# A change to a kernel

A Trainium2 kernel in raw Bass. Each change is traced through the code before it is run; then its result is given, and at the end why.

## The inputs

From the reference program:

~~~python
kernel_name = 'mk_seq_postln_d1_jaxref_r8_6734e9'
~~~

The reference program's inputs, by name, type and shape:

~~~text
L0_attn_x: float32 [8, 256, 128]
L0_attn_Wq: float32 [128, 128]
L0_attn_bq: float32 [128]
L0_attn_Wk: float32 [128, 8]
L0_attn_bk: float32 [8]
L0_attn_Wv: float32 [128, 8]
L0_attn_bv: float32 [8]
L0_attn_Wo: float32 [128, 128]
L0_attn_bo: float32 [128]
L0_ffn_g1: float32 [128]
L0_ffn_g2: float32 [128]
L0_ffn_wq: float32 [128, 1024]
L0_ffn_wk: float32 [128, 256]
L0_ffn_wv: float32 [128, 256]
L0_ffn_wo: float32 [1024, 128]
L0_ffn_router_w: float32 [128, 8]
L0_ffn_router_b: float32 [8]
L0_ffn_w1: float32 [8, 128, 256]
L0_ffn_w2: float32 [8, 128, 256]
L0_ffn_w3: float32 [8, 256, 128]
~~~

## The kernel

This version passes the check below. Parts that the changes do not touch are left out, as marked.

~~~python
from contextlib import ExitStack
import numpy as np
import concourse.bass as bass
from concourse import mybir
F32 = mybir.dt.float32
F32R = mybir.dt.float32r
BF16 = mybir.dt.bfloat16
ALU = mybir.AluOpType
ACT = mybir.ActivationFunctionType
AX = mybir.AxisListType
P = 128
NB, T, C = 8, 256, 128
NT = T // P
NTILES = NB * NT
H = 16
DA = C // H
DB = 64
HKV = 4
G = H // HKV
E, HID = 8, 256
CAP = NB * T // E
# ... lines 22 to 35 stand in the diff
BLOCKS = {DIAG0: (0, 0), OFF: (0, 1), DIAG1: (1, 1)}
CHUNKS = [(DIAG0, 0), (DIAG0, 1), (OFF, 0), (DIAG1, 0), (OFF, 1), (DIAG1, 1)]
KINDS_A = [DIAG0, OFF, DIAG1]
CHUNKS_A = [(kind, half) for kind in KINDS_A for half in range(2)]
NCH = len(CHUNKS)
ORDER = [("TA", "tv0"), ("TA", "tv1"), ("MA", "am0"), ("MA", "am1"), ("MB", "bm0"), ("MB", "bm1"),
# ... lines 42 to 48 left out
         ("PA", "qkv"), ("TB", "xfT"), ("SA", "av0"), ("PB", "r00"), ("PB", "r01"), ("PB", "r02"), ("TB", "lg"),
         ("PB", "r10"), ("PB", "r11"), ("PB", "r12"), ("SA", "av1"),
# ... lines 51 to 59 stand in the diff
    def __init__(self, banks):
        self.banks, self.at = banks, {}
        for step in range(FIRST, NB):
            for stage, name in ORDER:
# ... lines 64 to 79 stand in the diff
        return self.at[step, name] % self.banks
    def full(self, step, name):
# ... lines 82 to 84 left out
RING = Ring(4)
# ... lines 86 to 96 left out
    sb = np.concatenate([-np.sin(ang), np.sin(ang)], -1)
# ... lines 98 to 103 left out
    before = np.tile(np.tri(E, k=-1, dtype=np.float32).reshape(1, -1), (P, 1))
# ... lines 105 to 116 left out
CF_ID, CF_ROT, CF_IOTA, CF_DOWN, CF_ONES = 0, P, P + ROT, P + ROT + E, P + ROT + 2 * E
# ... lines 118 to 125 left out
E_A, E_B = len(CHUNKS_A), len(CHUNKS)
RG = P // 4
NROW = 3 * DA
# ... lines 129 to 132 left out
def build(nc, x, Wq, bq, Wk, bk, Wv, bv, Wo, bo, g1, g2, wq, wk, wv, wo, router_w, router_b,
          w1, w2, w3, cf, cb, out):
    with ExitStack() as ctx:
        inv_dram = nc.dram_tensor("inv_dram", (2 * H, P), F32, kind="Internal").ap()
        xs_dram = nc.dram_tensor("xs_dram", (ROWS + NB * T, C), F32, kind="Internal").ap()
        ys_dram = [nc.dram_tensor(f"ys_dram{i}", (P * n + 1, C), F32, kind="Internal").ap()
                   for i, n in enumerate(COUNT)]
        def rows(dram, lo, hi):
            return dram[P * lo:P * hi, :].rearrange("(t p) c -> p t c", p=P)
        def sb(name, shape, dt=F32):
            return ctx.enter_context(nc.sbuf_tensor(name, shape, dt))
        def psum(name, shape):
            return ctx.enter_context(nc.psum_tensor(name, shape, F32))
        def sem(name):
            return ctx.enter_context(nc.semaphore(name))
        ps_st = psum("ps_st", [P, 2, 2, 512])
        ps_r = psum("ps_r", [P, RING.banks, 512])
# ... lines 150 to 157 left out
        down = cft[:, CF_DOWN:CF_DOWN + E]
        spare = cft[:, CF_SPARE:CF_SPARE + NTILES]
        full_tiles = cft[:, CF_FULL:CF_FULL + 4]
        before = cft[:, CF_BEFORE:CF_BEFORE + E * E].rearrange("p (e f) -> p e f", e=E)
# ... lines 162 to 181 left out
        xf_all = x_all
# ... lines 183 to 194 left out
        pt = sb("pt", [P, 4, H, P])
# ... lines 196 to 210 left out
        vb = [sb(f"vb{u}", [P, NT, HKV, DB]) for u in range(2)]
        pvb = [sb(f"pvb{u}", [P, HKV // 2, NT, 512]) for u in range(2)]
        smb = sb("smb", [P, NT, 512])
# ... lines 214 to 226 left out
        ysb = flat_q[:, COUNT[0] * C:COUNT[0] * C + 4 * C].rearrange("p (a t c) -> p a t c", a=2, c=C)
# ... lines 228 to 234 left out
        oT = sb("oT", [P, HKV // 2, NT, G, P])
# ... lines 236 to 240 left out
        xf = sb("xf", [P, NT, C])
        xfT = sb("xfT", [P, T])
# ... lines 243 to 259 left out
        chosen = sb("chosen", [P, NTILES, E], BF16)
        over = late[:, 832:832 + 4 * E].rearrange("p (e j) -> p e j", e=E)
        pref = late[:, 864:864 + E * E].rearrange("p (e f) -> p e f", e=E)
        ended = late[:, 928:928 + COUNT[0] * E]
# ... lines 264 to 269 stand in the diff
        carrier = sb("carrier", [P, 1])
        map_in, share_in, keep_in = sem("map_in"), sem("share_in"), sem("keep_in")
        ch_in = sem("ch_in")
# ... lines 273 to 275 left out
        prod_e = sem("prod_e")
        hid_in = sem("hid_in")
# ... lines 278 to 284 stand in the diff
        wb_in = sem("wb_in")
        w12_in, w3_in = sem("w12_in"), sem("w3_in")
# ... lines 287 to 291 left out
        free = [sem(f"free{b}") for b in range(RING.banks)]
        sc_a, sc_b = sem("sc_a"), sem("sc_b")
        probs_a, probs_b = sem("probs_a"), sem("probs_b")
# ... lines 295 to 307 left out
        b_dma = sem("b_dma")
        inv_in = sem("inv_in")
        oT_in = sem("oT_in")
# ... lines 311 to 315 left out
        z_in = sem("z_in")
# ... lines 317 to 330 left out
        def emptied(eng, s, name):
            eng.wait_ge(free[RING.bank(s, name)], RING.freed(s, name) + 1)
# ... lines 333 to 337 left out
        def _(sp):
# ... lines 339 to 356 left out
            def divisors(s):
# ... lines 358 to 360 left out
                for b in range(2):
                    nc.sync.dma_start(oT[DB * b:DB * (b + 1)].rearrange("p k t g c -> p (k t g c)"),
                                      inv_dram[H * b:H * (b + 1), :].rearrange("(o h) c -> o (h c)", o=1)
                                      .broadcast_to([DB, H * P])) \
                        .then_inc(b_dma, 16)
            def row_of_max_a(s, t):
                emptied(sp, s, f"nm{t}")
                rows = qta[NROW::RG, :, P * t:P * (t + 1)]
                nc.sync.dma_start(rows.bitcast(F32), nega[t][:, :].bitcast(F32)).then_inc(r_dma[t], 16)
            for s in range(FIRST, NB):
                on = stages(s)
                if s + AHEAD["TA"] == NB:
                    sp.wait_ge(x1_in, NB)
# ... lines 374 to 391 left out
            sp.wait_ge(oT_in, 1 + NB - 1)
            nc.sync.dma_start(w3s, w3.rearrange("e (k p) c -> p e k c", p=P)).then_inc(w3_in, 16)
# ... lines 394 to 406 stand in the diff
                                  z_all[:, lo:hi, :]).then_inc(out_dma, 16)
            sp.wait_ge(out_dma, 16 * len(FINAL))
        @block.gpsimd
        def _(pool):
# ... lines 411 to 413 left out
            nc.gpsimd.memset(oT[:, 0, 0, 0, 0:1], 0.0).then_inc(oT_in, 1)
# ... lines 415 to 421 left out
            for u in range(2):
                ins = nc.gpsimd.memset(va[u][:, :, DA:DA + 1], 1.0)
            ins.then_inc(prep, 1)
            pool.wait_ge(c_in, C_IN)
            nc.gpsimd.tensor_copy(nrow[:, :, :].rearrange("p h (t c) -> p (h t) c", t=NT),
                                  kmask.unsqueeze(1).broadcast_to([P, H * NT, P])).then_inc(prep, 1)
# ... lines 428 to 440 left out
            def add_rotary(s, t):
                for i in range(3):
                    emptied(pool, s, f"p{t}{i}")
                    w = 512 if i < 2 else HKV * DB
                    part = qkr[:, t, 512 * i:512 * i + w]
                    nc.gpsimd.tensor_tensor(part, part, prod[:, (3 * t + i) % 2, 0:w], ALU.add).then_inc(add_in, 1)
            def scatter(i, lo, hi, src):
                pool.wait_ge(sc_in, i + 1)
                pool.wait_ge(z_dma, 48)
                for k in range(lo, hi):
                    nc.gpsimd.indirect_dma_start(xs_dram[:, :], bass.IndirectOffsetOnAxis(sidx[:, k:k + 1], 0),
                                                 src[:, k - lo, :], None).then_inc(sc_dma, 16)
            def keep_inputs(lo, hi, src):
                for k in range(lo, hi):
                    ins = nc.gpsimd.tensor_tensor(src[:, k - lo, :], src[:, k - lo, :],
                                                  wx[:, k:k + 1].broadcast_to([P, C]), ALU.mult)
                ins.then_inc(keep_in, 1)
            def gather(k, i, f):
                nc.gpsimd.indirect_dma_start(yg[i][:, k - PASSES[i][0], :], None, ys_dram[i][:, :],
# ... lines 460 to 466 stand in the diff
                            oT[:, k], pvb[1 - u][:, k, :, :].rearrange("p t (g c) -> p t g c", g=G), oT[:, k], ALU.mult)
                    ins.then_inc(oT_in, 1)
# ... lines 469 to 477 left out
                if "PB" in on:
                    pool.wait_ge(add_in, 6 * (s + 2) + 6)
                    if "SB" in on:
                        pool.wait_ge(full, RING.full(s, "sm1"))
# ... lines 482 to 486 left out
                if "TB" in on:
                    pool.wait_ge(xf_in, m + 1)
                    nc.gpsimd.tensor_copy(xf_all[:, NT * m:NT * (m + 1), :], xf[:, :, :]).then_inc(xfa_in, 1)
            lo, hi = PASSES[0]
            pool.wait_ge(sc_dma, 16 * (hi - lo))
            pool.wait_ge(share_in, 1)
# ... lines 493 to 515 stand in the diff
        def _(pe):
            order = iter(RING.at)
            def fill(s, name):
                assert next(order) == (s, name)
                b, f = RING.bank(s, name), RING.freed(s, name)
                if f > 0:
                    pe.wait_ge(free[b], f)
# ... lines 523 to 545 left out
            def scores_a(s, c):
                n = s + AHEAD["SA"]
                kind = KINDS_A[c]
                kt, qt = BLOCKS[kind]
# ... lines 550 to 557 left out
                for a in range(4):
                    rows = slice(RG * a, RG * a + NROW + 1)
# ... lines 560 to 632 left out
            def project_out(s):
                for t in range(NT):
                    o = fill(s, f"bo{t}")
                    if t == 0:
                        pe.wait_ge(oT_in, 1 + s)
# ... lines 638 to 655 left out
            def counts(part):
                lo, hi = PARTS[part]
                pe.wait_ge(oh_in, part + 1)
                fill(NB - (part == 0), f"cnt{part}")
                o = counted(part)
                nc.tensor.matmul(o, tri, oh_b[:, :, lo:hi, :], start=True, stop=False, skip_group_check=True)
                for i in range(hi - 1):
                    first = max(lo, i + 1)
                    mm = nc.tensor.matmul(o[:, :, first - lo:, :], cbt[:, CB_ONES:CB_ONES + P],
                                          oh_b[:, :, i, :].unsqueeze(2).broadcast_to([P, 2, hi - first, E]),
                                          start=False, stop=i == hi - 2, skip_group_check=True)
# ... lines 667 to 673 stand in the diff
                                 skip_group_check=True)
                for k in range(lo, hi):
                    mm = nc.tensor.matmul(o[:, k - lo + 1:, :], cbt[:, CB_ONES:CB_ONES + P],
                                          chosen[:, k, :].unsqueeze(1).broadcast_to([P, hi - k, E]),
# ... lines 678 to 683 stand in the diff
                    for j, kind in enumerate(blocks):
                        for b in range(2):
# ... lines 686 to 690 left out
            def scores(s, pair):
# ... lines 692 to 696 left out
                for c, o in zip(chunks, banks):
                    kind, half = CHUNKS[c]
                    kt, qt = BLOCKS[kind]
                    if c < 2:
                        pe.wait_ge(probs_a, E_A * min(s + AHEAD["SA"] - 1, NB - 1) + (E_A - 1 + c))
                    if s or c > 1:
                        pe.wait_ge(probs_b, E_B * s + (c - 1))
# ... lines 704 to 707 left out
                for c, o in zip(chunks, banks):
                    kind, half = CHUNKS[c]
                    kt, qt = BLOCKS[kind]
                    kk, qq = slice(P * kt, P * (kt + 1)), slice(P * qt, P * (qt + 1))
                    for kl, ql in ((False, False), (True, False), (False, True)):
                        for b in range(2):
                            rows = slice(DB * b, DB * (b + 1))
# ... lines 715 to 735 left out
            def values(s, i):
                if "SB" not in stages(s):
                    return
                qt, pair = i // 2, i % 2
                o = fill(s, f"bv{i}")
                pe.wait_ge(probs_b, s * E_B + (1, 2, 4, NCH)[i])
                blocks = [(DIAG0, 0)] if qt == 0 else [(OFF, 0), (DIAG1, 1)]
                for j, (kind, kt) in enumerate(blocks):
                    for b in range(2):
                        hk = 2 * pair + b
                        mm = nc.tensor.matmul(o[DB * b:DB * (b + 1), :], vb[s % 2][:, kt, hk, :],
                                              pt_b(kind)[:, G * hk:G * (hk + 1), :], start=j == 0,
                                              stop=j == len(blocks) - 1, tile_position=(0, DB * b))
                mm.then_inc(full, 1)
            def weights(s, qt):
                if "SB" not in stages(s):
                    return
                if s == NB - 1:
                    wide_weights(s, qt)
                    return
                o = fill(s, f"sm{qt}")
                blocks = [DIAG0] if qt == 0 else [OFF, DIAG1]
                for j, kind in enumerate(blocks):
                    for hk in range(HKV):
                        mm = nc.tensor.matmul(o[RG * hk:RG * (hk + 1), :], ones_f[:, 0:RG],
                                              pt_b(kind)[:, G * hk:G * (hk + 1), :], start=j == 0,
                                              stop=j == len(blocks) - 1, tile_position=(0, RG * hk))
                mm.then_inc(full, 1)
# ... lines 764 to 778 left out
            def step(s):
# ... lines 780 to 801 left out
                if s == NB - 1:
                    counts(0)
                maxima_a(s, 2, 4)
                if "TA" in on:
                    project_out_a(s)
# ... lines 807 to 818 stand in the diff
                if "PB" in on:
                    pe.wait_ge(xn_in, s + AHEAD["PB"] + 1)
                    turn_x(s, "bx", xn)
                if "TB" in on:
                    project_out(s)
                maxima_a(s, 8, 10)
# ... lines 825 to 832 stand in the diff
                if "PB" in on:
# ... lines 834 to 863 left out
            def turn_slots(n, i, g):
                for k, (lo, hi) in enumerate(CHUNKS_X[i]):
                    if lo <= g[0] < hi:
                        pe.wait_ge(xe_in[i][k], 16)
                o = fill(NB, f"xg{n}")
                for t, tile in enumerate(g):
# ... lines 870 to 878 stand in the diff
                    expert.update(zip(tiles, at))
            def up(n, i, g):
                emptied(pe, NB, f"xg{n}")
                if n > 1:
                    pe.wait_ge(prod_e, n - 1)
                for t, tile in enumerate(g):
                    mm = nc.tensor.matmul(ps_st[:, n % 2, t, :], xgT[n % 2][:, P * t:P * (t + 1)],
                                          w12_flat[:, bass.ds(expert[tile] * 2, 2 * HID)], start=True, stop=True)
                mm.then_inc(up_full, 1)
            def turn_hidden(n, g):
                pe.wait_ge(hid_in, n + 1)
                o = fill(NB, f"ht{n}").rearrange("p (t k c) -> p t k c", t=2, k=HK)
                for t in range(len(g)):
                    for k in range(HK):
                        mm = nc.tensor.transpose(o[:, t, k, :], hid[:, n % 2, t, P * k:P * (k + 1)], ident)
                mm.then_inc(full, 1)
            def down(n, g):
                emptied(pe, NB, f"ht{n}")
                o = fill(NB, f"dn{n}")
                for t, tile in enumerate(g):
                    at = expert.pop(tile)
                    for k in range(HK):
# ... lines 901 to 910 stand in the diff
                        project_out(NB)
                    if name == "xfT":
                        turn_tokens(NB)
                    if name == "lg":
                        logits(NB)
# ... lines 916 to 942 stand in the diff
                nc.vector.tensor_tensor(root.a[:, :], root.r0[:, :], root.r0[:, :], ALU.mult).then_inc(chain, 1)
# ... lines 944 to 946 left out
                nc.vector.tensor_scalar(root.a[:, :], root.a[:, :], -0.5, 1.5, ALU.mult, ALU.add).then_inc(chain, 1)
# ... lines 948 to 950 left out
            def mean_square(src, root, chain, at, var):
                for t in range(NT):
                    nc.vector.tensor_tensor_reduce(junk[:, t, :], src[:, t, :], src[:, t, :], 1.0, 0.0, ALU.mult,
                                                   ALU.add, root.ss[:, t:t + 1]).then_inc(chain, 1)
# ... lines 955 to 958 left out
            def reduce_rows(s, name, lo, hi, heads_of):
                for i in range(lo, hi):
                    b = filled(dve, s, f"{name}{i}")
                    nc.vector.tensor_reduce(heads_of(i), ps_r[:, b, :].rearrange("p (h k) -> p h k", h=4 if i < 4 else 2),
                                            AX.X, ALU.max).then_inc(free[b], 1)
# ... lines 964 to 975 left out
            def rotate_a(s):
# ... lines 977 to 986 left out
                half = DA // 2
# ... lines 988 to 1025 left out
            def layernorm_a(s):
# ... lines 1027 to 1029 left out
                for t in range(NT):
                    ins = nc.vector.tensor_scalar(x1_all[:, NT * m + t, :], y_a[:, t, :], mv[:, t, 0:1],
# ... lines 1032 to 1034 left out
            def rotate(s, t):
                n = s + AHEAD["PB"]
                for i in range(3):
# ... lines 1038 to 1044 left out
                    half = DB // 2
# ... lines 1046 to 1057 left out
            def split(s, t):
                u, n = s % 2, s + AHEAD["PB"]
                for i in range(3):
# ... lines 1061 to 1064 left out
                    if i < 2:
                        ins = nc.vector.tensor_tensor(qlo[u][:, 4 * i:4 * i + 4, cols], src,
                                                      qhi[u][:, 4 * i:4 * i + 4, cols].bitcast(F32), ALU.subtract)
                    else:
                        for k in range(2):
                            half = slice(DB * k, DB * (k + 1))
                            ins = nc.vector.tensor_tensor(klo[u][half, :, cols], src[half, 0:2],
                                                          kdiag[u][half, :, k, cols].bitcast(F32), ALU.subtract)
                    ins.then_inc(free[b], 1)
            def invert(s):
                dve.wait_ge(s_dma, 32 * s)
                nc.vector.reciprocal(sums[:, :], sums[:, :]).then_inc(inv_sb, 1)
            def step(s):
# ... lines 1078 to 1087 left out
                if s == NB - 1:
                    first_choices(0)
                    admit(0)
# ... lines 1091 to 1097 stand in the diff
                maxima(s, 2, 4)
                if "TA" in on:
# ... lines 1100 to 1105 left out
                if "PB" in on:
                    dve.wait_ge(r0_p, n + 1)
                    newton(root_p, chain_p, CHAIN_B * n + 2)
                    for t in range(NT):
                        ins = nc.vector.scalar_tensor_tensor(xn[:, t, :], x1[:, t, :], root_p.r[:, t:t + 1],
                                                             g1b[:, :], ALU.mult, ALU.mult)
                    ins.then_inc(xn_in, 1)
# ... lines 1113 to 1121 left out
                if "TB" in on:
# ... lines 1123 to 1126 left out
                    for t in range(NT):
                        ins = nc.vector.scalar_tensor_tensor(xf[:, t, :], y[:, t, :], root_t.r[:, t:t + 1],
                                                             g2b[:, :], ALU.mult, ALU.mult)
                    ins.then_inc(xf_in, 1)
# ... lines 1131 to 1135 left out
                    rotate_a(s)
                if "PB" in on:
# ... lines 1138 to 1143 stand in the diff
                    split(s, 1)
            at = [0]
            def link(ins):
                at[0] += 1
# ... lines 1148 to 1168 stand in the diff
                    link(ins)
                else:
                    ins.then_inc(oT_in, 1)
            def residual(s, m):
                for t in range(NT):
                    b = filled(dve, s, f"bo{t}")
                    TT(y[:, t, :], ps_r[:, b, 0:C], x1_all[:, NT * m + t, :], ALU.add).then_inc(free[b], 1)
                for t in range(NT):
                    emptied(dve, s, f"bo{t}")
                TT(z_all[:, NT * m:NT * (m + 1), :], x1_all[:, NT * m:NT * (m + 1), :], y[:, :, :], ALU.add) \
                    .then_inc(z_in, 1)
            def take_logits(s, m):
                b = filled(dve, s, "lg")
                V.tensor_copy(lg_all[:, NT * m:NT * (m + 1), :],
                              ps_r[:, b, 0:NT * E].rearrange("p (t e) -> p t e", t=NT)).then_inc(free[b], 1)
            def first_choices(part):
# ... lines 1185 to 1191 stand in the diff
                    link(TT(rt[:, 0, here], src, top[:, k, here].unsqueeze(2).broadcast_to([P, n, E]), ALU.is_equal))
                    link(TT(rt[:, 0, here], rt[:, 0, here], down.unsqueeze(1).broadcast_to([P, n, E]), ALU.mult))
                    link(V.tensor_reduce(ru[:, 0, here], rt[:, 0, here], AX.X, ALU.max))
                    link(TT(oh[:, k, here], rt[:, 0, here], ru[:, 0, here].unsqueeze(2).broadcast_to([P, n, E]),
# ... lines 1196 to 1201 left out
                TT(ru[:, 1, here], top[:, 1, here], top[:, 0, here], ALU.subtract).then_inc(oh_in, 1)
            def admit(part):
                lo, hi = PARTS[part]
                n = hi - lo
                here = slice(lo, hi)
                s = NB - (part == 0)
                b = filled(dve, s, f"cnt{part}")
                V.tensor_copy(rt[:, :, here], counted(part)).then_inc(free[b], 1)
                emptied(dve, s, f"cnt{part}")
                link(TT(rv[:, here], rt[:, 0, here], rt[:, 1, here], ALU.add))
                for k, seen in enumerate((rt[:, 0, here], rv[:, here])):
                    link(V.scalar_tensor_tensor(oh[:, k, here], seen, float(CAP), oh[:, k, here], ALU.is_lt, ALU.mult))
                for k in range(2):
                    link(TT(rt[:, k, here], oh[:, k, here], iota.unsqueeze(1).broadcast_to([P, n, E]), ALU.mult))
                link(TT(rv[:, here], rt[:, 0, here], rt[:, 1, here], ALU.max))
                link(V.tensor_reduce(slot[:, 0, here], rv[:, here], AX.X, ALU.max))
                TT(chosen[:, here], iota.unsqueeze(1).broadcast_to([P, n, E]),
                   slot[:, 0, here].unsqueeze(2).broadcast_to([P, n, E]), ALU.is_equal).then_inc(ch_in, 1)
            def shares(lo, hi, count):
                here = slice(lo, hi)
                dve.wait_ge(e_in, count)
# ... lines 1223 to 1227 left out
                link(TT(score[:, :, here], score[:, :, here], fits[:, :, here], ALU.subtract))
                link(TT(wy[:, here], fits[:, 0, here], fits[:, 1, here], ALU.add))
                TT(wx[:, here], score[:, 0, here], score[:, 1, here], ALU.add).then_inc(share_in, 1)
            def slots(i):
# ... lines 1232 to 1238 stand in the diff
                        full_tiles.unsqueeze(1).broadcast_to([P, E, 4]), ALU.is_gt))
                link(V.tensor_reduce(held, over[:, :, :], AX.X, ALU.add))
                link(TT(pref[:, :, :], held.unsqueeze(1).broadcast_to([P, E, E]), before, ALU.mult))
                link(V.tensor_reduce(first, pref[:, :, :], AX.X, ALU.add))
                link(V.tensor_scalar(last, first, float(P), float(P * START[i]), ALU.mult, ALU.add))
                TT(rt[:, 0, here], ranked(i)[:, 0:n, :], last.unsqueeze(1).broadcast_to([P, n, E]), ALU.add) \
                    .then_inc(free[b], 1)
# ... lines 1246 to 1256 left out
                V.tensor_scalar(tmap[:, START[i]:START[i] + count], ahead[:, 0:count], float(E - 1), float(HID),
                                ALU.min, ALU.mult).then_inc(map_in, 1)
# ... lines 1259 to 1263 left out
                step(s)
            def newton_root(v, a, r):
# ... lines 1266 to 1276 stand in the diff
                    dve.wait_ge(hid_in, n - 1)
                t = len(g)
                TT(gated[:, n % 2, 0:t, :], asb[:, n % 2, 0:t, :], ps_st[:, n % 2, 0:t, HID:], ALU.mult) \
                    .then_inc(prod_e, 1)
            def take_hidden(n, g):
                b = filled(dve, NB, f"ht{n}")
                w = len(g) * HID
                V.tensor_copy(hidT[:, n % 2].rearrange("p t k c -> p (t k c)")[:, 0:w], ps_r[:, b, 0:w]) \
                    .then_inc(free[b], 1)
            def take_outputs(n, g):
                b = filled(dve, NB, f"dn{n}")
                if n > 1:
# ... lines 1289 to 1310 stand in the diff
                for i in range(lo, hi):
                    ins = V.bn_aggr(fmv[:, i, :], fstat[:, i, :])
                link(ins)
                fv, fa, fr = (froot[:, x, lo:hi] for x in range(3))
                link(V.tensor_scalar(fv, fmv[:, lo:hi, 1], EPS_LN, None, ALU.add))
                newton_root(fv, fa, fr)
                for i in range(lo, hi):
# ... lines 1318 to 1330 stand in the diff
                    for t in range(NT):
# ... lines 1332 to 1365 stand in the diff
            nc.scalar.preload_act_table_set("natural_log_exp_and_others")
            act.wait_ge(w_in, W_IN)
# ... lines 1368 to 1374 left out
            def exp_a(s, c):
                n = s + AHEAD["SA"]
                kind, half = CHUNKS_A[c]
# ... lines 1378 to 1381 left out
            def exp(s, c):
                if "SB" in stages(s):
                    kind, half = CHUNKS[c]
                    act.wait_ge(sc_b, s * E_B + c + 1)
                    nc.scalar.activation(pt_b(kind)[:, 8 * half:8 * half + 8, :],
                                         ps_st[:, c % 2, :, :].rearrange("p b (h t) -> p (b h) t", h=4),
                                         ACT.Exp, scale=DB ** -0.5).then_inc(probs_b, 1)
            def neg_max(s):
# ... lines 1390 to 1392 left out
                nc.scalar.activation(negmax[:, :], ps_r[0:NT * H, b, 0:P], ACT.Copy, scale=-1.0) \
                    .then_inc(free[b], 1)
# ... lines 1395 to 1433 left out
            def high_parts(s, t):
                u = s % 2
                for i in range(3):
# ... lines 1437 to 1439 left out
                    if i < 2:
                        ins = nc.scalar.activation(qhi[u][:, 4 * i:4 * i + 4, cols], src, ACT.Copy)
# ... lines 1442 to 1446 left out
            def turned_tokens(s):
                b = filled(act, s, "xfT")
                nc.scalar.activation(xfT[:, :], ps_r[:, b, 0:T], ACT.Copy).then_inc(free[b], 1)
# ... lines 1450 to 1506 left out
            def weigh(lo, hi, count):
                act.wait_ge(oh_in, count)
                nc.scalar.activation(ru[:, 2, lo:hi], ru[:, 1, lo:hi], ACT.Exp).then_inc(e_in, 1)
            for s in range(FIRST, NB):
                step(s)
            def copy(n, g):
                act.wait_ge(up_full, n + 1)
                if n > 1:
                    act.wait_ge(prod_e, n - 1)
                t = len(g)
                nc.scalar.activation(asb[:, n % 2, 0:t, :], ps_st[:, n % 2, 0:t, 0:HID], ACT.Copy).then_inc(a_in, 1)
            def take_slots(n, g):
                b = filled(act, NB, f"xg{n}")
                w = len(g) * P
                nc.scalar.activation(xgT[n % 2][:, 0:w], ps_r[:, b, 0:w], ACT.Copy).then_inc(free[b], 1)
            def gelu(n, g):
                act.wait_ge(prod_e, n + 1)
                if n > 1:
                    filled(act, NB, f"ht{n - 2}")
# ... lines 1526 to 1546 stand in the diff
def kernel(**inputs):
    import concourse.bacc as bacc
# ... lines 1549 to 1560 left out
~~~

## The check

Each version is built for the chip and then run in the instruction-level simulator with its race detector on. The run must end, and the outputs must be finite and agree with the reference within bounds. A version can fail by a data race, a semaphore race, a deadlock, NaN or inf, wrong values, a read of memory that it has not written, or a refusal by the build. The simulator fills memory that was never written with NaN and refuses most reads of bytes that still belong to an earlier tile. The race detector takes semaphore waits and drains, with what follows from them, as order. Queue order serves between TensorE's matmuls and transposes, except in the row-tile case below; on another engine it does not order a compute instruction's write after an earlier compute instruction's read, whatever the distance. It also counts as data races, when nothing orders them, two engines on one PSUM bank and 32-partition quadrant, reads included; two matmuls from different row tiles of one tiling mode into one bank and quadrant; and two Pool instructions in which different Q7 cores both read or both write the same 16 partitions, the cores being counted from each operand's start partition. A wait on an engine's compute instruction covers its earlier compute instructions. Most reads of SBUF or PSUM bytes last written under another tensor's name are refused, padding included.

## Change 1, to the kernel above

~~~diff
--- before.py
+++ after.py
@@ -22,14 +22,17 @@
 EPS_LN, EPS_RMS = 1e-5, 1e-6
 NEG = -1e30
 PASSES = [(0, NTILES - 2 * NT), (NTILES - 2 * NT, NTILES)]
-PARTS = [PASSES[0], (NTILES - 2 * NT, NTILES - NT), (NTILES - NT, NTILES)]
+PARTS = PASSES
 COUNT = [hi - lo + E - 1 for lo, hi in PASSES]
 START = [0, COUNT[0]]
 ROWS = P * 4 * E
 assert P * sum(COUNT) < ROWS
-GROUPS = [[list(range(START[i] + k, START[i] + min(k + 2, COUNT[i]))) for k in range(0, COUNT[i], 2)] for i in range(2)]
+GROUPS = [(i, list(range(START[i] + k, START[i] + min(k + 2, COUNT[i])))) for i in range(2) for k in range(0, COUNT[i], 2)]
+NG = len(GROUPS)
+NG0 = (COUNT[0] + 1) // 2
 CHUNKS_X = [[(START[i] + k, START[i] + min(k + 4, COUNT[i])) for k in range(0, COUNT[i], 4)] for i in range(2)]
-FINAL = [(0, 6), (6, 12), (12, 16)]
+GATHERS = [(0, 6), (6, 12), (12, 16)]
+FINAL = PASSES
 QA = DA * (H + 1)
 QB = (H + HKV) * DB
 DIAG0, OFF, DIAG1 = 0, 1, 2
@@ -51,9 +54,8 @@
          ("PA", "qT0"), ("PA", "qT1"), ("PA", "kT0"), ("PA", "kT1")]
 AHEAD = {"PA": 4, "MA": 3, "SA": 3, "TA": 2, "PB": 2, "MB": 1, "SB": 0, "TB": -1}
 FIRST = -AHEAD["PA"]
-AT_LAST = {"bv0": ["bv0", "cnt0"], "bv2": ["bv2", "rk0"], "sm0": ["ws00", "ws01"], "sm1": ["ws10", "ws11"]}
-BETWEEN = {(0, 0, 0): ["cnt1"], (0, 0, 1): ["bo0", "bo1"], (0, 2, 1): ["xfT"], (0, 3, 0): ["lg"], (0, 4, 0): ["cnt2"],
-           (0, 5, 0): ["rk1"]}
+AT_LAST = {"bv0": ["bv0", "cnt0"], "sm0": ["ws00", "ws01", "rk0"], "bv3": [], "sm1": ["ws10", "ws11", "bv3"]}
+BETWEEN = {(0, 1): ["bo0", "bo1"], (2, 1): ["xfT"], (3, 0): ["lg"], (4, 0): ["cnt1"], (5, 0): ["rk1"]}
 def stages(step):
     return {x for x, a in AHEAD.items() if 0 <= step + a < NB}
 class Ring:
@@ -64,16 +66,12 @@
                 if stage in stages(step):
                     for n in AT_LAST.get(name, [name]) if step == NB - 1 else [name]:
                         self.add(step, n)
-        n = 0
-        for i, groups in enumerate(GROUPS):
-            self.add(NB, f"xg{n}")
-            for k in range(len(groups)):
-                for name in BETWEEN.get((i, k, 0), []) + [f"ht{n - 1}"] * (k > 0) \
-                        + [f"xg{n + 1}"] * (k + 1 < len(groups)) + [f"dn{n - 2}"] * (k > 1) + BETWEEN.get((i, k, 1), []):
-                    self.add(NB, name)
-                n += 1
-            for name in (f"ht{n - 1}", f"dn{n - 2}", f"dn{n - 1}"):
+        self.add(NB, "xg0")
+        for n in range(NG + 1):
+            for name in BETWEEN.get((n, 0), []) + [f"ht{n - 1}"] * (n > 0) + [f"xg{n + 1}"] * (n + 1 < NG) \
+                    + [f"dn{n - 2}"] * (n > 1) + BETWEEN.get((n, 1), []):
                 self.add(NB, name)
+        self.add(NB, f"dn{NG - 1}")
     def add(self, step, name):
         self.at[step, name] = len(self.at)
     def bank(self, step, name):
@@ -264,6 +262,7 @@
         held, first, last = (late[:, 1096 + E * i:1096 + E * (i + 1)] for i in range(3))
         ahead = late[:, 1120:1120 + COUNT[0]]
         fits, score = (late[:, at:at + 2 * NTILES].rearrange("p (k t) -> p k t", k=2) for at in (736, 1220))
+        inv_t = sb("inv_t", [P, 512 // RG])
         wy, wx = (late[:, at:at + NTILES] for at in (768, 784))
         fmv = late[:, 1140:1140 + 2 * NTILES].rearrange("p (t k) -> p t k", k=2)
         froot = late[:, 1172:1172 + 3 * NTILES].rearrange("p (k t) -> p k t", k=3)
@@ -278,7 +277,7 @@
         zx_in, z_dma, sc_in, sc_dma = sem("zx_in"), sem("z_dma"), sem("sc_in"), sem("sc_dma")
         xe_in = [[sem(f"xe_in{i}{k}") for k in range(len(CHUNKS_X[i]))] for i in range(2)]
         ys_dma = [sem("ys_dma0"), sem("ys_dma1")]
-        yg_in = [sem(f"yg_in{i}") for i in range(len(FINAL))]
+        yg_in = [sem(f"yg_in{i}") for i in range(len(GATHERS))]
         chain_f, fin_in = sem("chain_f"), sem("fin_in")
         inv_sb = sem("inv_sb")
         w_in, c_in = sem("w_in"), sem("c_in")
@@ -394,13 +393,10 @@
             sp.wait_ge(sc_dma, 16 * (PASSES[0][1] - PASSES[0][0]))
             for k, (lo, hi) in enumerate(CHUNKS_X[0]):
                 nc.sync.dma_start(xe[0][:, lo:hi, :], rows(xs_dram, lo, hi)).then_inc(xe_in[0][k], 16)
-            n = 0
-            for i, groups in enumerate(GROUPS):
-                for g in groups:
-                    emptied(sp, NB, f"dn{n}")
-                    nc.sync.dma_start(rows(ys_dram[i], g[0] - START[i], g[-1] + 1 - START[i]), ysb[:, n % 2, 0:len(g), :]) \
-                        .then_inc(ys_dma[n % 2], 16)
-                    n += 1
+            for n, (i, g) in enumerate(GROUPS):
+                emptied(sp, NB, f"dn{n}")
+                nc.sync.dma_start(rows(ys_dram[i], g[0] - START[i], g[-1] + 1 - START[i]), ysb[:, n % 2, 0:len(g), :]) \
+                    .then_inc(ys_dma[n % 2], 16)
             for i, (lo, hi) in enumerate(FINAL):
                 sp.wait_ge(fin_in, i + 1)
                 nc.sync.dma_start(out.rearrange("b (t p) c -> p (b t) c", p=P)[:, lo:hi, :],
@@ -460,7 +456,7 @@
                                              bass.IndirectOffsetOnAxis(gidx[:, k:k + 1], 0)).then_inc(yg_in[f], 16)
             for s in range(FIRST, NB):
                 on, u, m = stages(s), s % 2, s - 1
-                if "TB" in on and s < NB - 1:
+                if "TB" in on:
                     pool.wait_ge(b_dma, 32 * s)
                     for k in range(HKV // 2):
                         ins = nc.gpsimd.tensor_tensor(
@@ -493,23 +489,21 @@
             keep_inputs(lo, hi, xf_all)
             pool.wait_ge(xfa_in, NB - 1)
             pool.wait_ge(xf_in, NB)
-            scatter(1, *PARTS[1], xf_all[:, PARTS[1][0]:, :])
-            scatter(1, *PARTS[2], xf)
+            scatter(1, NTILES - 2 * NT, NTILES - NT, xf_all[:, NTILES - 2 * NT:, :])
+            scatter(1, NTILES - NT, NTILES, xf)
             pool.wait_ge(sc_dma, 16 * NTILES)
             for k, (lo, hi) in enumerate(CHUNKS_X[1]):
                 nc.gpsimd.dma_start(xe[1][:, lo - START[1]:hi - START[1], :], rows(xs_dram, lo, hi)) \
                     .then_inc(xe_in[1][k], 16)
             pool.wait_ge(share_in, 2)
-            keep_inputs(*PARTS[1], xf_all[:, PARTS[1][0]:, :])
-            keep_inputs(*PARTS[2], xf)
-            n = len(GROUPS[0])
+            keep_inputs(NTILES - 2 * NT, NTILES - NT, xf_all[:, NTILES - 2 * NT:, :])
+            keep_inputs(NTILES - NT, NTILES, xf)
             for a in range(2):
-                pool.wait_ge(ys_dma[a], 16 * ((n + 1 - a) // 2))
+                pool.wait_ge(ys_dma[a], 16 * ((NG0 + 1 - a) // 2))
             for k in range(*PASSES[0]):
                 gather(k, 0, k // 6)
-            n += len(GROUPS[1])
             for a in range(2):
-                pool.wait_ge(ys_dma[a], 16 * ((n + 1 - a) // 2))
+                pool.wait_ge(ys_dma[a], 16 * ((NG + 1 - a) // 2))
             for k in range(*PASSES[1]):
                 gather(k, 1, 2)
         @block.tensor
@@ -667,7 +661,7 @@
                 mm.then_inc(full, 1)
             def ranks(i):
                 lo, hi = PASSES[i]
-                pe.wait_ge(ch_in, (1, 3)[i])
+                pe.wait_ge(ch_in, i + 1)
                 fill(NB - 1 + i, f"rk{i}")
                 o = ranked(i)
                 nc.tensor.matmul(o[:, 0:hi - lo, :], tri, chosen[:, lo:hi, :], start=True, stop=False,
@@ -678,6 +672,7 @@
                                           start=False, stop=k == hi - 1, skip_group_check=True)
                 mm.then_inc(full, 1)
             def wide_weights(s, qt):
+                pe.wait_ge(probs_b, s * E_B + (2, NCH)[qt])
                 for k in range(HKV // 2):
                     o = fill(s, f"ws{qt}{k}")
                     blocks = [DIAG0] if qt == 0 else [OFF, DIAG1]
@@ -807,12 +802,12 @@
                 maxima(s, 2, 4)
                 values(s, 1)
                 weights(s, 0)
+                if s == NB - 1:
+                    ranks(0)
                 scores(s, 1)
                 maxima_a(s, 4, 6)
                 maxima(s, 4, 6)
                 values(s, 2)
-                if s == NB - 1:
-                    ranks(0)
                 maxima_a(s, 6, 8)
                 max_rows_a(s, 0)
                 scores(s, 2)
@@ -825,8 +820,12 @@
                 maxima(s, 6, 8)
                 if "PB" in on:
                     project(s, 0)
-                values(s, 3)
-                weights(s, 1)
+                if s == NB - 1:
+                    weights(s, 1)
+                    values(s, 3)
+                else:
+                    values(s, 3)
+                    weights(s, 1)
                 maxima_a(s, 10, 12)
                 max_rows_a(s, 1)
                 maxima(s, 8, 10)
@@ -870,9 +869,10 @@
                     mm = nc.tensor.transpose(o[:, P * t:P * (t + 1)], xe[i][:, tile - START[i], :], ident)
                 mm.then_inc(full, 1)
             expert = {}
-            def find_experts(i, k):
-                tiles = [tile for g in GROUPS[i][k:k + 2] for tile in g]
+            def find_experts(n):
+                tiles = [tile for _, g in GROUPS[n:n + 2] for tile in g]
                 if tiles:
+                    pe.wait_ge(map_in, GROUPS[min(n + 1, NG - 1)][0] + 1)
                     _, at = nc.values_load_multi_w_load_instructions(
                         tmap[0:1, tiles[0]:tiles[-1] + 1], engines=[mybir.EngineType.PE],
                         min_val=0, max_val=(E - 1) * HID)
@@ -901,10 +901,10 @@
                         mm = nc.tensor.matmul(o[:, C * t:C * (t + 1)], hidT[:, n % 2, t, k, :],
                                               w3_flat[:, bass.ds(at + C * k, C)], start=k == 0, stop=k == HK - 1)
                 mm.then_inc(full, 1)
-            def between(i, k, half):
-                for name in BETWEEN.get((i, k, half), []):
-                    if name in ("cnt1", "cnt2"):
-                        counts(int(name[3:]))
+            def between(n, half):
+                for name in BETWEEN.get((n, half), []):
+                    if name == "cnt1":
+                        counts(1)
                     if name == "rk1":
                         ranks(1)
                     if name == "bo0":
@@ -916,27 +916,23 @@
             pe.wait_ge(w12_in, 32)
             pe.wait_ge(w3_in, 16)
             pe.wait_ge(probs_b, NB * E_B)
-            n = 0
-            for i, groups in enumerate(GROUPS):
-                pe.wait_ge(map_in, i + 1)
-                turn_slots(n, i, groups[0])
-                find_experts(i, 0)
-                for k, g in enumerate(groups):
-                    up(n, i, g)
-                    if k % 2:
-                        find_experts(i, k + 1)
-                    between(i, k, 0)
-                    if k > 0:
-                        turn_hidden(n - 1, groups[k - 1])
-                    if k + 1 < len(groups):
-                        turn_slots(n + 1, i, groups[k + 1])
-                    if k > 1:
-                        down(n - 2, groups[k - 2])
-                    between(i, k, 1)
-                    n += 1
-                turn_hidden(n - 1, groups[-1])
-                down(n - 2, groups[-2])
-                down(n - 1, groups[-1])
+            turn_slots(0, *GROUPS[0])
+            find_experts(0)
+            for n, (i, g) in enumerate(GROUPS):
+                up(n, i, g)
+                if n % 2:
+                    find_experts(n + 1)
+                between(n, 0)
+                if n > 0:
+                    turn_hidden(n - 1, GROUPS[n - 1][1])
+                if n + 1 < NG:
+                    turn_slots(n + 1, *GROUPS[n + 1])
+                if n > 1:
+                    down(n - 2, GROUPS[n - 2][1])
+                between(n, 1)
+            turn_hidden(NG - 1, GROUPS[NG - 1][1])
+            down(NG - 2, GROUPS[NG - 2][1])
+            down(NG - 1, GROUPS[NG - 1][1])
         @block.vector
         def _(dve):
             def newton(root, chain, at):
@@ -1091,7 +1087,6 @@
                     invert_weights(s, 0)
                     slots(0)
                     shares(*PASSES[0], 1)
-                    scale_values(s, 1 - s % 2)
                 maxima_a(s, 2, 4)
                 if "TA" in on:
                     residual_a(s)
@@ -1138,6 +1133,7 @@
                     split(s, 0)
                 if s == NB - 1:
                     divide_values(s, 0)
+                    invert_weights(s, 1)
                 if "TB" in on:
                     take_logits(s, m)
                 if "PB" in on:
@@ -1148,21 +1144,20 @@
                 ins.then_inc(chain_r, 1)
                 dve.wait_ge(chain_r, at[0])
             TT, V = nc.vector.tensor_tensor, nc.vector
-            def scale_values(s, u):
-                dve.wait_ge(b_dma, 32 * s)
-                for k in range(HKV // 2):
-                    ins = TT(oT[:, k], pvb[u][:, k, :, :].rearrange("p t (g c) -> p t g c", g=G), oT[:, k], ALU.mult)
-                ins.then_inc(oT_in, 1)
             def invert_weights(s, t):
+                turned = vb[0][:, :, :, :].rearrange("p t k d -> p (t k d)")
                 for k in range(HKV // 2):
                     b = filled(dve, s, f"ws{t}{k}")
-                    V.reciprocal(smb[:, k, :], ps_r[:, b, :]).then_inc(free[b], 1)
+                    V.transpose(turned, ps_r[:, b, :]).then_inc(free[b], 1)
+                    emptied(dve, s, f"ws{t}{k}")
+                    link(V.reciprocal(inv_t[:, :], turned.rearrange("p (j r) -> p j r", r=RG)[:, :, 0]))
+                    link(V.transpose(smb[:, k, :].rearrange("p (j r) -> p j r", r=RG),
+                                     inv_t[:, :].unsqueeze(2).broadcast_to([P, 512 // RG, RG])))
             def divide_values(s, t):
                 if t == 0:
                     filled(dve, s, "bo1")
                 emptied(dve, s, ("bv1", "bv3")[t])
                 for k in range(HKV // 2):
-                    emptied(dve, s, f"ws{t}{k}")
                     ins = TT(oT[:, k, t], pvb[s % 2][:, k, t, :].rearrange("p (g c) -> p g c", g=G),
                              smb[:, k, :].rearrange("p (g c) -> p g c", g=G), ALU.mult)
                 if t == 0:
@@ -1185,7 +1180,7 @@
                 lo, hi = PARTS[part]
                 n = hi - lo
                 here = slice(lo, hi)
-                emptied(dve, NB - 2 + part, "lg")
+                emptied(dve, NB - 2 + 2 * part, "lg")
                 src = lg_all[:, here, :]
                 for k in range(2):
                     link(V.tensor_reduce(top[:, k, here], src, AX.X, ALU.max))
@@ -1232,7 +1227,7 @@
                 lo, hi = PASSES[i]
                 n, count = hi - lo, COUNT[i]
                 here = slice(lo, hi)
-                dve.wait_ge(ch_in, (1, 3)[i])
+                dve.wait_ge(ch_in, i + 1)
                 b = filled(dve, NB - 1 + i, f"rk{i}")
                 total = ranked(i)[:, n, :]
                 link(TT(over[:, :, :], total.unsqueeze(2).broadcast_to([P, E, 4]),
@@ -1266,11 +1261,11 @@
                 I32 = mybir.dt.int32
                 link(V.tensor_scalar(a.bitcast(I32), v.bitcast(I32), 1, None, ALU.logical_shift_right))
                 link(V.tensor_scalar(r.bitcast(I32), a.bitcast(I32), -1, 0x5f3759df, ALU.mult, ALU.add))
+                link(V.tensor_scalar(v, v, -0.5, None, ALU.mult))
                 for _ in range(3):
                     link(TT(a, r, r, ALU.mult))
                     link(TT(a, a, v, ALU.mult))
-                    link(V.tensor_scalar(a, a, -0.5, 1.5, ALU.mult, ALU.add))
-                    link(TT(r, r, a, ALU.mult))
+                    link(V.scalar_tensor_tensor(r, a, 1.5, r, ALU.add, ALU.mult))
             def gate(n, g):
                 dve.wait_ge(a_in, n + 1)
                 if n > 1:
@@ -1289,22 +1284,22 @@
                     dve.wait_ge(ys_dma[n % 2], 16 * (n // 2))
                 V.tensor_copy(ysb[:, n % 2, 0:len(g), :], ps_r[:, b, 0:len(g) * C].rearrange("p (t c) -> p t c", c=C)) \
                     .then_inc(free[b], 1)
-            def combine(f):
-                lo, hi = FINAL[f]
-                i = f // 2
-                dve.wait_ge(keep_in, (1, 3)[i])
-                dve.wait_ge(yg_in[f], 16 * (hi - lo))
+            def add_kept(lo, hi, count):
+                dve.wait_ge(keep_in, count)
                 for k in range(lo, hi):
-                    kept = xf[:, k - PARTS[2][0], :] if k >= PARTS[2][0] else xf_all[:, k, :]
+                    kept = xf[:, k - (NTILES - NT), :] if k >= NTILES - NT else xf_all[:, k, :]
                     ins = TT(z_all[:, k, :], z_all[:, k, :], kept, ALU.add)
                 link(ins)
+            def add_outputs(part):
+                lo, hi = GATHERS[part]
+                i = part // 2
+                dve.wait_ge(yg_in[part], 16 * (hi - lo))
                 for k in range(lo, hi):
                     ins = V.scalar_tensor_tensor(z_all[:, k, :], yg[i][:, k - PASSES[i][0], :], wy[:, k:k + 1],
                                                  z_all[:, k, :], ALU.mult, ALU.add)
                 link(ins)
             def layernorm(f):
                 lo, hi = FINAL[f]
-                combine(f)
                 for i in range(lo, hi):
                     ins = V.bn_stats(fstat[:, i, :], z_all[:, i, :])
                 link(ins)
@@ -1318,13 +1313,11 @@
                     ins = V.tensor_scalar(z_all[:, i, :], z_all[:, i, :], fmv[:, i, 0:1], froot[:, 2, i:i + 1],
                                           ALU.subtract, ALU.mult)
                 ins.then_inc(fin_in, 1)
-            def between(i, k, half):
-                if (i, k, half) == (0, 0, 0):
-                    admit(1)
-                if (i, k, half) == (0, 0, 1):
+            def between(n, half):
+                if (n, half) == (0, 1):
                     residual(NB, NB - 1)
                     mean_square(y, root_t, chain_t, CHAIN_B * (NB - 1), var_t)
-                if (i, k, half) == (0, 1, 0):
+                if (n, half) == (1, 0):
                     dve.wait_ge(var_t, NB)
                     newton_root(root_t.v[:, :], root_t.a[:, :], root_t.r[:, :])
                     dve.wait_ge(xfa_in, NB - 1)
@@ -1332,34 +1325,40 @@
                         ins = V.scalar_tensor_tensor(xf[:, t, :], y[:, t, :], root_t.r[:, t:t + 1], g2b[:, :],
                                                      ALU.mult, ALU.mult)
                     ins.then_inc(xf_in, 1)
-                if (i, k, half) == (0, 3, 0):
+                if (n, half) == (3, 0):
                     take_logits(NB, NB - 1)
-                    first_choices(2)
-                if (i, k, half) == (0, 4, 0):
-                    admit(2)
-                if (i, k, half) == (0, 5, 0):
+                    first_choices(1)
+                if (n, half) == (4, 0):
+                    admit(1)
+                if (n, half) == (5, 0):
                     slots(1)
-                if (i, k, half) == (0, 8, 1):
+                if (n, half) == (8, 1):
                     shares(*PASSES[1], 2)
-            invert_weights(NB - 1, 1)
+                if (n, half) == (12, 1):
+                    dve.wait_ge(z_in, NB)
+                    add_kept(0, 6, 1)
+                if (n, half) == (13, 1):
+                    add_kept(6, 12, 1)
+                if (n, half) == (14, 1):
+                    add_kept(12, 16, 3)
+                if (n, half) == (15, 1):
+                    add_outputs(0)
             divide_values(NB - 1, 1)
-            first_choices(1)
-            n = 0
-            for i, groups in enumerate(GROUPS):
-                for k, g in enumerate(groups):
-                    gate(n, g)
-                    between(i, k, 0)
-                    if k > 0:
-                        take_hidden(n - 1, groups[k - 1])
-                    if k > 1:
-                        take_outputs(n - 2, groups[k - 2])
-                    between(i, k, 1)
-                    n += 1
-                take_hidden(n - 1, groups[-1])
-                take_outputs(n - 2, groups[-2])
-                take_outputs(n - 1, groups[-1])
-            for f in range(len(FINAL)):
-                layernorm(f)
+            for n, (i, g) in enumerate(GROUPS):
+                gate(n, g)
+                between(n, 0)
+                if n > 0:
+                    take_hidden(n - 1, GROUPS[n - 1][1])
+                if n > 1:
+                    take_outputs(n - 2, GROUPS[n - 2][1])
+                between(n, 1)
+            take_hidden(NG - 1, GROUPS[NG - 1][1])
+            take_outputs(NG - 2, GROUPS[NG - 2][1])
+            take_outputs(NG - 1, GROUPS[NG - 1][1])
+            add_outputs(1)
+            layernorm(0)
+            add_outputs(2)
+            layernorm(1)
         @block.scalar
         def _(act):
             nc.scalar.dma_start(x_all[:, 0:NT, :], x[0].rearrange("(t p) c -> p t c", p=P)).then_inc(x0_in, 16)
@@ -1526,21 +1525,18 @@
                 t = len(g)
                 nc.scalar.activation(hid[:, n % 2, 0:t, :], gated[:, n % 2, 0:t, :], ACT.Gelu).then_inc(hid_in, 1)
             nc.scalar.preload_act_table_set("gelu_and_others")
-            n = 0
-            for i, groups in enumerate(GROUPS):
-                take_slots(n, groups[0])
-                for k, g in enumerate(groups):
-                    copy(n, g)
-                    if k + 1 < len(groups):
-                        take_slots(n + 1, groups[k + 1])
-                    gelu(n, g)
-                    if (i, k) == (0, 2):
-                        turned_tokens(NB)
-                    if (i, k) == (0, 7):
-                        nc.scalar.preload_act_table_set("natural_log_exp_and_others")
-                        weigh(*PASSES[1], 3)
-                        nc.scalar.preload_act_table_set("gelu_and_others")
-                    n += 1
+            take_slots(0, GROUPS[0][1])
+            for n, (i, g) in enumerate(GROUPS):
+                copy(n, g)
+                if n + 1 < NG:
+                    take_slots(n + 1, GROUPS[n + 1][1])
+                gelu(n, g)
+                if n == 2:
+                    turned_tokens(NB)
+                if n == 7:
+                    nc.scalar.preload_act_table_set("natural_log_exp_and_others")
+                    weigh(*PASSES[1], 2)
+                    nc.scalar.preload_act_table_set("gelu_and_others")
 _NAMES = ["L0_attn_x", "L0_attn_Wq", "L0_attn_bq", "L0_attn_Wk", "L0_attn_bk", "L0_attn_Wv", "L0_attn_bv",
           "L0_attn_Wo", "L0_attn_bo", "L0_ffn_g1", "L0_ffn_g2", "L0_ffn_wq", "L0_ffn_wk", "L0_ffn_wv",
           "L0_ffn_wo", "L0_ffn_router_w", "L0_ffn_router_b", "L0_ffn_w1", "L0_ffn_w2", "L0_ffn_w3"]
~~~

### Trace

**Step 1. Hunks in order.**
- Constants: `PARTS = PASSES`. `GROUPS` becomes flat `(i, tiles)`, with new `NG` and `NG0`. `GATHERS` holds the old `FINAL`, and `FINAL = PASSES`.
- Ring tables: at the last step `rk0` follows `ws01`, and `bv3` follows `ws11`. `BETWEEN` is re-keyed.
- `Ring.__init__`: one pipeline over all the groups.
- New SBUF tensor `inv_t`. `yg_in` is sized by `GATHERS`.
- SP: a flat loop for `ysb` stores. Two final stores.
- Pool: the `oT` multiply also runs at s = 7. Scatter, keep and `ys_dma` counts are rewritten.
- PE: `ch_in` counts, an early `probs_b` wait, `ranks(0)` moved, weights before values(3), `map_in` wait inside `find_experts`, flat loop.
- DVE: `scale_values` removed. `invert_weights` uses transposes through `vb[0]` and `inv_t`. `newton_root` is algebraically rewritten. `combine` is split into `add_kept` and `add_outputs`.
- ACT: flat loop, `weigh(..., 2)`.

**Step 2. Group numbers.** `PASSES` is (0,12),(12,16), so `COUNT` is [19, 11] and `START` is [0, 19]. Pass 0 gives 10 groups (group 9 is [18]) and pass 1 gives 6 (group 10 is [19, 20], group 15 is [29]). `NG` = 16 and `NG0` = 10. `find_experts` runs for n = 0, 2, ..., 16. At 8 it takes tiles 16..18 with `map_in` 1; at 10 it takes 19..22 with `map_in` 2; at 16 the list is empty. Since 10 is even, no pair straddles the passes. Every `up(n)` comes after the load of its tile.

**Step 3. Does the ring match PE order (`assert next(order)`)?** Ring: xg0; n=0: xg1, bo0, bo1; n=1: ht0, xg2; n=2: ht1, xg3, dn0, xfT; n=3: lg, ht2, xg4, dn1; n=4: cnt1, ht3, xg5, dn2; n=5: rk1, ht4, and so on. At n=16 come ht15 and dn14, then dn15. PE runs `up`, `between(n,0)`, `turn_hidden(n-1)`, `turn_slots(n+1)`, `down(n-2)`, `between(n,1)`, then the three tail calls. These agree. In step 7, `ranks(0)` follows `weights(s,0)`, and weights then values(3) gives ws10, ws11, bv3. Lines 42 to 48 of `ORDER` are left out; the PE code has `values(s,3)` and `weights(s,1)` adjacent, which agrees with the substitution.

**Step 4. Can four banks deadlock?** At s = 7 only SB and TB are on. The visible order is bv0, cnt0, bv1, ws00, ws01, rk0, bv2, bo0, bo1, ws10, ws11, bv3, xfT, lg, xg0.
- rk0 needs cnt0 freed (`admit(0)`), and `admit` also gives its `ch_in` 1. bo0 and bo1 need ws00 and ws01 freed, which `invert_weights(s,0)` does.
- ws10 needs rk0 freed, which `slots(0)` does. lg needs ws10 freed: DVE runs `invert_weights(s, 1)` before `take_logits`, which closes it. Left in its old place after the steps, that call would have stalled lg.
- xg0 needs ws11, freed in the same call. xg1 needs bv3, emptied elsewhere; no DVE line frees it, and the emptying code is left out.
- In the pipeline lg needs ht1 freed (DVE, n=2), and cnt1 needs lg (n=3). `first_choices(1)` gives `oh_in` 2 before PE's counts(1). `admit(1)` at (4,0) gives `ch_in` 2 before rk1 is read at (5,0). ACT's `turned_tokens(NB)` after gelu(2) precedes what PE's logits wants at n=3.
No cycle appears.

**Step 5. `oT_in`.** Pool's memset gives 1, and s = 1..7 give seven more, so 8 stands before `project_out(7)` and SP's `sp.wait_ge(oT_in, 1 + NB - 1)`. `divide_values(7,1)` gives 9, and `project_out(NB)` waits for 9. At s = 7, `pvb[1 - u]` is `pvb[0]`, step 6's values. DVE's write to `oT[:, k, 0]` is behind `filled(dve, s, "bo1")`, which is behind PE's wait on Pool. The removed DVE multiply waited `b_dma` 32*s; Pool now waits the same value. The count is exact and ordered.

**Step 6. Are the transposed reciprocals right?** DVE transpose works in 32×32 blocks, as the Trainium skill's Vector page says. `turned` has 2·4·64 = 512 columns. With block row a and column block j, `turned[32a+r, 32j+i]` is `ps[32a+i, 32j+r]`. The sums are written per `b` over `DB` = 64 rows; the matmul operands are left out, but the wide form serves as divisor for every row of a head, so rows in a quadrant are equal. Column i = 0 then gives `inv_t[32a+r, j] = 1/sum[32j+r]`. The second transpose of the 32-fold broadcast gives `smb[32a+i, 32j+r] = 1/sum[32j+r]`. That is the old value. Shapes: [P,16] and [P,16,32] on both sides, fp32. DVE may read PSUM in fp32 and the outputs are SBUF. The Trainium skill does not say whether a stride-0 transpose input is refused; this is the main build risk.

**Step 7. Hazards of the scratch.** Who else touches `vb[0]`? `values(s,i)` reads `vb[s % 2]`, so step 7 reads `vb[1]`; `vb[0]` was last read in `values(6,3)`, before ws00 on PE. `filled(dve, s, "ws00")` thus covers it. The transpose increments `free[b]`, and `emptied` waits for it before the reciprocal reads `turned`. Both later instructions are linked, so the next k neither overwrites `turned` nor `inv_t` early. `smb` is rewritten for t = 1 after `divide_values(s,0)`; does that end in a wait? Its `t == 0` branch is `link(ins)`, which does. A possible alias of `vb[0]` with a later buffer stands in left-out lines.

**Step 8. Routing parts.** `emptied(dve, NB - 2 + 2 * part, "lg")` gives 6 and 8. Part 1 takes tiles 12..15, whose last logits come at NB. `oh_in` totals 2, `ch_in` 2, `e_in` 2 and `share_in` 2, and the waits ask for those. `counts(1)` starts its second matmuls at `max(12, i+1)` and stops at i = 14. `counted` is left out.

**Step 9. The early probabilities wait.** `wide_weights` waits `probs_b` for 7·6+2 or 7·6+6. For qt = 1 all six chunks need scores(s,2), issued earlier on PE, so moving weights ahead of values(3) reads finished data.

**Step 10. Expert buffers across the pass boundary.** PE is now at group 10 while group 8 is still in flight. `up(n)` waits `prod_e` n-1, so gate(n-2) has read `ps_st[n%2]`; gate had waited for `a_in`. `take_hidden(n)` follows ht n, which PE issued after `down(n-2)`, the older reader of that `hidT` half. `xgT[n%2]` is refilled after xg n, which follows `up(n-2)`. `take_outputs(10)` waits `ys_dma[0]` ≥ 80 before writing `ysb[0]`, so each in-flight slot is closed before reuse. Pool waits 80 and 80 for pass 0, then 128 and 128: (10+1)//2 = 5, 11//2 stays 5 or 10//2 = 5, then 8 each.

**Step 11. Final sums.** `keep_in` reaches 1 then 3. `add_kept` covers 0..6, 6..12, 12..16, with tiles 14 and 15 from `xf`. `z_in` 8 stands after `residual(NB)`. Pool's second keep needs `share_in` 2 from DVE (8,1), before (14,1). `add_outputs(0)` at (15,1) needs pass 0's gathers; dn9 is taken at n = 11, so they can finish. `layernorm(0)` covers 12 tiles after parts 0 and 1; `layernorm(1)` follows part 2. SP stores twice and waits 32.

**Step 12. `newton_root`.** The seed reads v before `v *= -0.5`, linked. Then a = r², a = -0.5·v·r², r = (a + 1.5)·r: the same iteration. The scaled v is read only there in the printed code.

**Step 13. Weighing.** No printed line shows a fault. The riskiest access is the write to `vb[0]` as scratch, closed by `filled(dve, s, f"ws{t}{k}")` behind PE's last read of it; behind it stand the broadcast transpose's legality and unseen aliases. The forecast is a pass.

Verdict before the run: it passes the check (chance of passing: 77 in 100).

### Result

The version passed the check. It also gave the right result on a Trainium2 chip.

## Why change 1 passed

A near version failed with a data race:

~~~text
RaceCondition: Single-core race (core 0)
READ(pt) without proper synchronization with prior op WRITE(pt) which is Activation instruction #369, but this READ is only synchronized with Activation instructions through #368.
Prior Instruction I-7362 : ACT Activation wait:S[sc_b]>=47 out=[dt.float32@pt_set+3072:[[8192, 128], [1, 1024]]] in=[dt.float32@ps_st_set:[[2048, 128], [1, 1024]], 0, 0.125, 0] func=ActivationFunctionType.Exp  update:S[probs_b]++1
[cut]
~~~

From that version to this one:

~~~diff
--- before.py
+++ after.py
@@ -673,4 +673,5 @@
                 mm.then_inc(full, 1)
             def wide_weights(s, qt):
+                pe.wait_ge(probs_b, s * E_B + (2, NCH)[qt])
                 for k in range(HKV // 2):
                     o = fill(s, f"ws{qt}{k}")
@@ -1133,4 +1134,5 @@
                 if s == NB - 1:
                     divide_values(s, 0)
+                    invert_weights(s, 1)
                 if "TB" in on:
                     take_logits(s, m)
@@ -1342,5 +1344,4 @@
                 if (n, half) == (15, 1):
                     add_outputs(0)
-            invert_weights(NB - 1, 1)
             divide_values(NB - 1, 1)
             for n, (i, g) in enumerate(GROUPS):
~~~

The change issues `weights(s, 1)` ahead of `values(s, 3)` at s = 7. In the earlier kernel `values(s, 3)` came first, and its `pe.wait_ge(probs_b, s * E_B + (1, 2, 4, NCH)[i])` asked for 42 + 6 = 48, so the following `wide_weights` read finished probabilities. After the swap the highest such printed wait on PE before it is the one in `values(s, 2)`, 42 + 4 = 46, which covers chunks 0 to 3 only. `scores` asks for no more: 45 and 46 for chunks 4 and 5.

The near version lacks the new wait. Its message fits: the write waits `S[sc_b]>=47`, and 7·6 + c + 1 = 47 gives c = 4, the chunk `(OFF, 1)`, one of the blocks of qt = 1. Activation is synchronized through #368, and the write is #369. The message does not name the reader; it is likely the matmul of `wide_weights(7, 1)`.

`pe.wait_ge(probs_b, s * E_B + (2, NCH)[qt])` asks for 48, all six chunks, and for 44 at qt = 0. The rule is the checker's, shown in the message: a read in another engine must be ordered after the write by waits or drains and what follows from them; here that is a wait on the producer's increment. The skill's overview says engines run in parallel and synchronize only through semaphores. The near version also kept `invert_weights(NB - 1, 1)` after the steps; the message shown reports only the race, not what that would bring.

The trace in hindsight. The forecast was right. Step 9 decided it: it quoted the new wait as 7·6+6 = 48, which covers the near version's race, though its closing words lean on `scores(s,2)` being issued earlier on PE; the wait, not issue order, makes the data finished. Step 4's remark on the old place of `invert_weights` matches the other edit; no message shown reports that stall. Steps 4, 6, 7 and 8 rested partly on left-out lines: the freeing of bv3, the operands of the wide matmuls, aliases of `vb[0]`, and `counted`. The pass settles that the build accepts the broadcast transpose input, and the chip run gave the right result.

To carry over. When a matmul is moved ahead of another on PE, check which semaphore wait inside the one it passes was covering its own reads, and recount what the remaining earlier waits cover.
